# Fused two-layer graph kernel for N=8192: masked-softmax attention, spectral diffusion and two residual layer norms in raw Bass

A Trainium2 kernel in raw Bass, reviewed for correctness before it was run.

## The reference

~~~python
import numpy as np
import jax
import jax.numpy as jnp
def _softmax(x, axis=-1):
    return jax.nn.softmax(x, axis=axis)
def _gelu(x):
    return jax.nn.gelu(x, approximate=True)
def _silu(x):
    return jax.nn.silu(x)
def _sigmoid(x):
    return jax.nn.sigmoid(x)
def _layernorm(x, axis=-1, eps=1e-5):
    m = jnp.mean(x, axis=axis, keepdims=True)
    v = jnp.var(x, axis=axis, keepdims=True)
    return (x - m) / jnp.sqrt(v + eps)
def _scatter_add(tgt, idx, src, axis=0):
    return tgt.at[idx].add(src)
def _segment_sum(src, seg, n):
    return jax.ops.segment_sum(src, seg, n)
kernel_name = 'mk_adj_resnorm_d2_adj_128_a2e952'
def setup_inputs(seed: int = 0):
    np.random.seed(seed)
    _w = jnp.asarray
    def _rec_inputs():
        import jax
        import jax.numpy as jnp
        _gk = jax.random.key(seed)
        x = -0.000929 + 1 * jax.random.normal(jax.random.fold_in(_gk, 1), (8192, 128), jnp.float32)
        _a = jax.random.bernoulli(jax.random.fold_in(_gk, 2), 0.000976562, (8192, 8192))
        _af = _a.astype(jnp.float32)
        adj = _af
        return x, adj
    x, adj = _rec_inputs()
    def _L0_gnn_setup():
        import jax, jax.numpy as jnp
        import numpy as np
        N, EMB, HID = (8192, 128, 128)
        key = jax.random.key(seed)
        k1, k2, k3, k4, k5, k6, k7, k8 = jax.random.split(key, 8)
        inlayer = jax.random.normal(k1, (N, EMB), dtype=jnp.float32)
        inlayer2 = jax.random.normal(k2, (N, 2 * EMB), dtype=jnp.float32)
        adj_mat = jax.random.randint(k3, (N, N), 0, 2).astype(jnp.float32)
        W1 = jax.random.normal(k4, (HID, 2 * EMB), dtype=jnp.float32) / np.sqrt(2 * EMB)
        w2 = jax.random.normal(k5, (HID,), dtype=jnp.float32) / np.sqrt(HID)
        b2 = jax.random.normal(k6, (), dtype=jnp.float32) * 0.01
        w3 = jax.random.normal(k7, (HID,), dtype=jnp.float32) / np.sqrt(HID)
        b3 = jax.random.normal(k8, (), dtype=jnp.float32) * 0.01
        return {'inlayer': inlayer, 'inlayer2': inlayer2, 'adj_mat': adj_mat, 'W1': W1, 'w2': w2, 'b2': b2, 'w3': w3, 'b3': b3}
    _L0_gnn_all = _L0_gnn_setup()
    _L0_gnn_in = {k: v for k, v in _L0_gnn_all.items() if k in ('inlayer2', 'W1', 'w2', 'b2', 'w3', 'b3', )}
    del _L0_gnn_all
    def _L1_gnn_setup():
        import jax, jax.numpy as jnp
        import numpy as np
        V0, V1, C = (64, 128, 128)
        V = V0 * V1
        key = jax.random.key(seed)
        ks = jax.random.split(key, 8)
        x = jax.random.normal(ks[0], (V, C), dtype=jnp.float32)
        edge_index = jax.random.randint(ks[1], (2, 100), 0, V)
        L = jnp.zeros((2, 2), dtype=jnp.float32)
        mass = jax.random.uniform(ks[2], (V,), dtype=jnp.float32) + 0.5
        evals0 = jax.random.uniform(ks[3], (V0,), dtype=jnp.float32) * 2.0
        evals1 = jax.random.uniform(ks[4], (V1,), dtype=jnp.float32) * 2.0
        evecs = jax.random.normal(ks[5], (V, V), dtype=jnp.float32) / np.float32(np.sqrt(V))
        diffusion_time = jax.random.uniform(ks[6], (2, C), dtype=jnp.float32)
        return {'x': x, 'edge_index': edge_index, 'L': L, 'mass': mass, 'evals0': evals0, 'evals1': evals1, 'evecs': evecs, 'diffusion_time': diffusion_time}
    _L1_gnn_all = _L1_gnn_setup()
    _L1_gnn_in = {k: v for k, v in _L1_gnn_all.items() if k in ('edge_index', 'L', 'mass', 'evals0', 'evals1', 'diffusion_time', )}
    del _L1_gnn_all
    return {
        "x": x,
        "adj": adj,
        "L0_gnn_inlayer2": _L0_gnn_in["inlayer2"],
        "L0_gnn_W1": _L0_gnn_in["W1"],
        "L0_gnn_w2": _L0_gnn_in["w2"],
        "L0_gnn_b2": _L0_gnn_in["b2"],
        "L0_gnn_w3": _L0_gnn_in["w3"],
        "L0_gnn_b3": _L0_gnn_in["b3"],
        "L1_gnn_edge_index": _L1_gnn_in["edge_index"],
        "L1_gnn_L": _L1_gnn_in["L"],
        "L1_gnn_mass": _L1_gnn_in["mass"],
        "L1_gnn_evals0": _L1_gnn_in["evals0"],
        "L1_gnn_evals1": _L1_gnn_in["evals1"],
        "L1_gnn_diffusion_time": _L1_gnn_in["diffusion_time"],
    }
def reference(x, adj, L0_gnn_inlayer2, L0_gnn_W1, L0_gnn_w2, L0_gnn_b2, L0_gnn_w3, L0_gnn_b3, L1_gnn_edge_index, L1_gnn_L, L1_gnn_mass, L1_gnn_evals0, L1_gnn_evals1, L1_gnn_diffusion_time):
    import jax
    import jax.numpy as jnp
    def _L0_gnn_ref(inlayer, inlayer2, adj_mat, W1, w2, b2, w3, b3):
        import jax, jax.numpy as jnp
        import numpy as np
        N, EMB, HID = (8192, 128, 128)
        in_fts = jnp.einsum('ne,he->nh', inlayer2, W1)
        f1 = in_fts @ w2 + b2
        f2 = in_fts @ w3 + b3
        logits = f1[:, None] + f2[None, :]
        logits = adj_mat * logits
        bias_mat = -1000000000.0 * (1.0 - (adj_mat > 0).astype(jnp.float32))
        coefs = jax.nn.softmax(jax.nn.leaky_relu(logits, 0.01) + bias_mat, axis=1)
        vals = coefs @ inlayer
        return vals
    def _L1_gnn_ref(x, edge_index, L, mass, evals0, evals1, evecs, diffusion_time):
        import jax, jax.numpy as jnp
        import numpy as np
        V0, V1, C = (64, 128, 128)
        V = V0 * V1
        x_spec = evecs.T @ (x * mass[:, None])
        e0 = jnp.exp(-evals0[:, None] * diffusion_time[0][None, :])
        e1 = jnp.exp(-evals1[:, None] * diffusion_time[1][None, :])
        diffusion_coefs = (e0[:, None, :] * e1[None, :, :]).reshape(V0 * V1, C)
        x_diffuse = evecs @ (diffusion_coefs * x_spec)
        return x_diffuse
    x = _layernorm(x + _L0_gnn_ref(x, L0_gnn_inlayer2, adj, L0_gnn_W1, L0_gnn_w2, L0_gnn_b2, L0_gnn_w3, L0_gnn_b3), axis=-1)
    x = _layernorm(x + _L1_gnn_ref(x, L1_gnn_edge_index, L1_gnn_L, L1_gnn_mass, L1_gnn_evals0, L1_gnn_evals1, adj, L1_gnn_diffusion_time), axis=-1)
    return x
_drawn_inputs = setup_inputs
def setup_inputs(seed=0):
    import zlib
    import numpy as np
    out = dict(_drawn_inputs(seed))
    spreads = {'L1_gnn_L': (0.0, 0.1)}
    factors = {}
    for name, (base, spread) in spreads.items():
        noise = np.random.default_rng([zlib.crc32(name.encode()), seed]).standard_normal(out[name].shape)
        drawn = base * np.exp(spread * noise) if base else spread * noise
        out[name] = jnp.asarray(drawn.astype(out[name].dtype))
    for name, factor in factors.items():
        out[name] = (out[name] * factor).astype(out[name].dtype)
    return out
~~~

## The kernel

A first version; none has passed the check yet.

The kernel computes both layers in one launch, reading the fp32 adjacency once and leaving two one-byte copies in DRAM (row-major and transposed) for the diffusion products. Attention is factored into per-column weights and per-row factors, so each row block needs only two 0/1 masks multiplied against precomputed tables. Wide fp32 operands are split into an fp16 high part and an fp16 remainder, placed side by side as moving columns and recombined after PSUM. Five engine programs run in hand-synchronised loops with rings for adjacency chunks, pieces and slabs.

~~~python
import concourse.bass as bass
from concourse import mybir
from contextlib import ExitStack
P = 128
def build(nc, adj, x, in2T, W1, w23, b23, mass_t, evals0, evals1, dt_rows, out):
    fp32, bf16, fp16 = mybir.dt.float32, mybir.dt.bfloat16, mybir.dt.float16
    fp8, u8 = mybir.dt.float8e4, mybir.dt.uint8
    ALU, ACT, AX = mybir.AluOpType, mybir.ActivationFunctionType, mybir.AxisListType
    N, C = x.shape
    EMB2 = in2T.shape[0]
    KE = EMB2 // P
    T = N // P
    BT = 8
    BW = BT * P
    NB = T // BT
    CB = 2
    CW = CB * BW
    NCH = N // CW
    HB = NB // 2
    Z = 2 * (C + 1)
    ZL = C + 1
    LO = 2.0 ** 11
    ZS = 2.0 ** 6
    YS = 2.0 ** 8
    GS = 2.0 ** -2
    EPS = 1e-5
    SLOPE = 0.01
    G = NB
    PI = 8
    NPC = T // PI
    RING = 4
    adjT8 = nc.dram_tensor("adjT8", (T, P, T * P), u8, kind="Internal").ap()
    adj8 = nc.dram_tensor("adj8", (G, P, T, BW), u8, kind="Internal").ap()
    x1_d = nc.dram_tensor("x1_d", (T, P, C), fp32, kind="Internal").ap()
    x_t = x.rearrange("(t p) c -> t p c", p=P)
    out_t = out.rearrange("(t p) c -> t p c", p=P)
    adj_t = adj.rearrange("(t p) j -> t p j", p=P)
    ctx = ExitStack()
    with ctx:
        def sb(name, shape, dt):
            return ctx.enter_context(nc.sbuf_tensor(name, shape, dt))
        def sem(name):
            return ctx.enter_context(nc.semaphore(name))
        f2_region = sb("f2_region", [P, N * 4], u8)
        f2row = f2_region[:, :].bitcast(fp32)
        piece = f2_region[:, :].bitcast(fp8).rearrange("p (r t j) -> p r t j", r=RING, t=PI)
        piece_b = f2_region[:, :].rearrange("p (r t j) -> p r t j", r=RING, t=PI)
        z_region = sb("z_region", [P, T * 2 * Z * 2], u8)
        z = z_region[:, :].bitcast(fp16).rearrange("p (t m c) -> p t m c", m=2, c=Z)
        in2 = z_region[:, 0:KE * N * 4].bitcast(fp32).rearrange("p (k n) -> p k n", k=KE)
        z2 = z_region[:, 0:T * 2 * C * 2].bitcast(fp16).rearrange("p (t c) -> p t c", t=T)
        slab_b = z_region[:, N * 4:N * 4 + RING * N].rearrange("p (r j) -> p r j", r=RING)
        slab = z_region[:, N * 4:N * 4 + RING * N].bitcast(fp8).rearrange("p (r j) -> p r j", r=RING)
        y_region = sb("y_region", [P, T * 2 * C * 2], u8)
        y = y_region[:, :].bitcast(fp16).rearrange("p (t c) -> p t c", t=T)
        x_all = y_region[:, :].bitcast(fp32).rearrange("p (t c) -> p t c", t=T)
        a_ring = sb("a_ring", [P, NCH, CW], bf16)
        wide = sb("wide", [P, 3, CW], bf16)
        spos = wide[:, 0, :]
        labels = wide[:, 1:3, :]
        wide_f = [wide[:, k, :].bitcast(fp32).rearrange("p (t c) -> p t c", t=BT) for k in range(3)]
        labT = sb("labT", [P, 2, BW], bf16)
        m_pos = sb("m_pos", [P, 2, BW], bf16)
        m_neg = sb("m_neg", [P, 2, BW], bf16)
        aT_half = sb("aT_half", [P, 2, HB * BW], u8)
        aN_half = sb("aN_half", [P, 2, HB * BW], u8)
        ident = sb("ident", [P, P], bf16)
        inv_n = sb("inv_n", [P, P], fp32)
        w1s = sb("w1s", [P, EMB2], fp32)
        w23s = sb("w23s", [P, 2], fp32)
        b23s = sb("b23s", [P, 2], fp32)
        v23 = sb("v23", [P, KE, 2], fp32)
        v3rep = sb("v3rep", [P, KE, P], fp32)
        f1 = sb("f1", [P, T], fp32)
        nf1 = sb("nf1", [P, T], fp32)
        f2 = sb("f2", [P, T], fp32)
        top = sb("top", [P, 4], fp32)
        F2 = sb("F2", [P, 1], fp32)
        tmp_a = sb("tmp_a", [P, T], fp32)
        tmp_b = sb("tmp_b", [P, T], fp32)
        row_pos = sb("row_pos", [P, 2, T], fp32)
        row_neg = sb("row_neg", [P, 2, T], fp32)
        wj = sb("wj", [P, 2, T], fp32)
        mass = sb("mass", [P, T], fp32)
        xmean = sb("xmean", [P, C], fp32)
        eps = sb("eps", [P, 1], fp32)
        ev0 = sb("ev0", [P, T], fp32)
        ev1 = sb("ev1", [P, 1], fp32)
        dts = sb("dts", [P, 2, C], fp32)
        e1 = sb("e1", [P, C], fp32)
        xt = sb("xt", [P, 2, C], fp32)
        u = sb("u", [P, ZL], fp32)
        col = sb("col", [P, 4], fp32)
        tt = sb("tt", [P, C], fp32)
        st = sb("st", [P, 6], fp32)
        mv = sb("mv", [P, 2], fp32)
        sd = sb("sd", [P, 1], fp32)
        x1 = sb("x1", [P, 2, C], fp32)
        ym = sb("ym", [P, C], fp32)
        bank = [ctx.enter_context(nc.psum_tensor(f"bank{k}", [P, 512], fp32)) for k in range(8)]
        tp = [bank[4 + k][:, :].bitcast(bf16) for k in range(4)]
        def acc(ib_par, m):
            return bank[2 * ib_par + m][:, 0:Z]
        weights_loaded, consts_loaded, in2_loaded, x_loaded = map(sem, (
            "weights_loaded", "consts_loaded", "in2_loaded", "x_loaded"))
        ident_step, ones_ready = sem("ident_step"), sem("ones_ready")
        v_summed, v_ready, fcol_summed, frow_summed, frow_ready, mean_summed, mean_ready = map(sem, (
            "v_summed", "v_ready", "fcol_summed", "frow_summed", "frow_ready", "mean_summed", "mean_ready"))
        dve_prep, act_prep = sem("dve_prep"), sem("act_prep")
        zt_ready, zhi_ready, zd_ready, zlo_ready = map(sem, ("zt_ready", "zhi_ready", "zd_ready", "zlo_ready"))
        adj_loaded = [sem(f"adj_loaded{k}") for k in range(NCH)]
        spos_ready, labels_ready, transposed, labT_ready, aT_ready, masks_ready, multiplied = map(sem, (
            "spos_ready", "labels_ready", "transposed", "labT_ready", "aT_ready", "masks_ready", "multiplied"))
        aN_ready = sem("aN_ready")
        aT_stored = [sem(f"aT_stored{k}") for k in range(2)]
        aN_stored = [sem(f"aN_stored{k}") for k in range(2)]
        xt_loaded = [sem(f"xt_loaded{k}") for k in range(2)]
        x1_stored = [sem(f"x1_stored{k}") for k in range(2)]
        fin, sd_ready, y_step = sem("fin"), sem("sd_ready"), sem("y_step")
        piece_loaded = [sem(f"piece_loaded{k}") for k in range(RING)]
        piece_used = sem("piece_used")
        lo_ready, spec_step, e_arg_ready, e_ready, zh2_ready, z2_ready = map(sem, (
            "lo_ready", "spec_step", "e_arg_ready", "e_ready", "zh2_ready", "z2_ready"))
        slab_loaded = [sem(f"slab_loaded{k}") for k in range(RING)]
        rows_done, lo3_ready, fin3, sd3_ready = map(sem, ("rows_done", "lo3_ready", "fin3", "sd3_ready"))
        xr_loaded = [sem(f"xr_loaded{k}") for k in range(2)]
        out_stored = [sem(f"out_stored{k}") for k in range(2)]
        FIN = 13
        FIN3 = 6
        SPEC = 4
        YST = 3
        block = ctx.enter_context(nc.Block())
        def ab(t, shape):
            return t.to_broadcast(shape)
        waits_passed = {n: sem(f"waits_passed_{n}") for n in ("sp", "pool", "dve", "pe")}
        def passed(eng, name):
            eng.sem_inc(waits_passed[name], 1)
        @block.sync
        def _(sp):
            sp.dma_start(w1s[:, :], W1).then_inc(weights_loaded, 16)
            sp.dma_start(w23s[:, :], w23).then_inc(weights_loaded, 16)
            sp.dma_start(b23s[:, :], b23.partition_broadcast(P)).then_inc(weights_loaded, 16)
            sp.dma_start(in2, in2T.rearrange("(k p) n -> p k n", p=P)).then_inc(in2_loaded, 16)
            sp.dma_start(x_all, x.rearrange("(t p) c -> p t c", p=P)).then_inc(x_loaded, 16)
            sp.dma_start(mass[:, :], mass_t).then_inc(consts_loaded, 16)
            sp.dma_start(ev0[:, :], evals0.partition_broadcast(P)).then_inc(consts_loaded, 16)
            sp.dma_start(ev1[:, :], evals1).then_inc(consts_loaded, 16)
            sp.dma_start(dts[:, :, :], dt_rows.partition_broadcast(P)).then_inc(consts_loaded, 16)
            def x1_store(ib, par):
                sp.wait_ge(fin, FIN * ib + FIN)
                passed(sp, "sp")
                sp.dma_start(x1_d[ib], x1[:, par, :]).then_inc(x1_stored[par], 16)
            def row_block(ib, par, first):
                if not first:
                    sp.wait_ge(fin, FIN * (ib - 2) + 9)
                passed(sp, "sp")
                sp.dma_start(xt[:, par, :], x_t[ib]).then_inc(xt_loaded[par], 16)
                for h in range(2):
                    sp.wait_ge(aN_ready, NCH * ib + NCH // 2 * (h + 1))
                    passed(sp, "sp")
                    sp.dma_start(adj8[h * HB:(h + 1) * HB, :, ib].rearrange("g p j -> p g j"),
                                 aN_half[:, h, :].rearrange("p (g j) -> p g j", g=HB)
                                 ).then_inc(aN_stored[h], 16)
                    sp.wait_ge(aT_ready, NB * ib + HB * (h + 1))
                    passed(sp, "sp")
                    sp.dma_start(adjT8[ib, :, h * HB * BW:(h + 1) * HB * BW],
                                 aT_half[:, h, :]).then_inc(aT_stored[h], 16)
                    if h == 0 and not (first and par == 0):
                        x1_store(ib - 1, 1 - par)
            row_block(0, 0, True)
            row_block(1, 1, True)
            with sp.Fori(1, T // 2) as q:
                for par in range(2):
                    row_block(2 * q + par, par, False)
            x1_store(T - 1, 1)
            for h in range(2):
                sp.wait_ge(aN_stored[h], 16 * T)
            sp.wait_ge(spos_ready, NCH * T)
            def load_piece(g, k, reuse):
                if reuse:
                    sp.wait_ge(piece_used, NPC * g + k - RING + 1)
                passed(sp, "sp")
                sp.dma_start(piece_b[:, k % RING], adj8[g, :, k * PI:(k + 1) * PI, :]
                             ).then_inc(piece_loaded[k % RING], 16)
            for k in range(NPC):
                load_piece(0, k, k >= RING)
            with sp.Fori(1, G) as g:
                for k in range(NPC):
                    load_piece(g, k, True)
            for h in range(2):
                sp.wait_ge(aT_stored[h], 16 * T)
                sp.wait_ge(x1_stored[h], 16 * (T // 2))
            sp.wait_ge(multiplied, NB * T)
            def out_store(ib, par):
                sp.wait_ge(fin3, FIN3 * ib + FIN3)
                passed(sp, "sp")
                sp.dma_start(out_t[ib], x1[:, par, :]).then_inc(out_stored[par], 16)
            def load_slab(ib, k, first):
                if not first:
                    sp.wait_ge(rows_done, ib - RING + 1)
                passed(sp, "sp")
                sp.dma_start(slab_b[:, k, :], adjT8[ib]).then_inc(slab_loaded[k], 16)
            def load_x1(ib, par, first):
                if not first:
                    sp.wait_ge(fin3, FIN3 * (ib - 2) + 2)
                passed(sp, "sp")
                sp.dma_start(xt[:, par, :], x1_d[ib]).then_inc(xr_loaded[par], 16)
            sp.wait_ge(fin, FIN * T)
            for k in range(RING):
                load_slab(k, k, True)
            for k in range(2):
                load_x1(k, k, True)
            with sp.Fori(0, T // RING - 1) as q:
                for k in range(RING):
                    ib = RING * q + k
                    out_store(ib, k % 2)
                    load_x1(ib + 2, k % 2, False)
                    load_slab(ib + RING, k, False)
            for k in range(RING):
                ib = T - RING + k
                out_store(ib, k % 2)
                if k < 2:
                    load_x1(ib + 2, k % 2, False)
            for par in range(2):
                sp.wait_ge(out_stored[par], 16 * (T // 2))
        @block.gpsimd
        def _(pool):
            pool.memset(ident[:, :], 0.0).then_inc(ident_step, 1)
            pool.memset(inv_n[:, :], 1.0 / N).then_inc(ones_ready, 1)
            pool.memset(eps[:, :], EPS).then_inc(ones_ready, 1)
            pool.wait_ge(ident_step, 1)
            pool.affine_select(out=ident[:, :], in_=ident[:, :], compare_op=ALU.not_equal, fill=1.0,
                               base=0, pattern=[[-1, P]], channel_multiplier=1).then_inc(ident_step, 1)
            def load(ib, c):
                pool.dma_start(a_ring[:, c, :], adj_t[ib, :, c * CW:(c + 1) * CW]).then_inc(adj_loaded[c], 16)
            def pack(ib, c, reuse):
                pool.wait_ge(adj_loaded[c], 16 * ib + 16)
                if reuse and c % 2 == 0:
                    pool.wait_ge(aN_stored[c // 2], 16 * ib)
                passed(pool, "pool")
                dst = aN_half[:, c // 2, (c % 2) * CW:(c % 2 + 1) * CW].bitcast(fp8)
                pool.tensor_copy(dst, a_ring[:, c, :], saturate=False).then_inc(aN_ready, 1)
            def reload(ib, c):
                pool.wait_ge(aN_ready, NCH * ib + c + 1)
                pool.wait_ge(labels_ready, NCH * ib + c + 1)
                load(ib + 1, c)
            def y_of(ib, par, first=False):
                if not first:
                    pool.wait_ge(y_step, YST * ib)
                pool.wait_ge(fin, FIN * ib + FIN)
                pool.tensor_tensor(ym[:, :], x1[:, par, :], ab(mass[:, bass.ds(ib, 1)], [P, C]), ALU.mult
                                   ).then_inc(y_step, 1)
                pool.wait_ge(y_step, YST * ib + 1)
                pool.tensor_copy(y[:, ib, 0:C], ym[:, :]
                                 ).then_inc(y_step, 1)
                pool.wait_ge(y_step, YST * ib + 2)
                pool.tensor_tensor(y[:, ib, C:2 * C], ym[:, :], y[:, ib, 0:C], ALU.subtract
                                   ).then_inc(y_step, 1)
            def row_block(ib, par, first, last):
                for c in range(NCH):
                    pack(ib, c, not (first and par == 0))
                    if not last:
                        reload(ib, c)
                    if c == 2 and not (first and par == 0):
                        y_of(ib - 1, 1 - par, first)
            for c in range(NCH):
                load(0, c)
            pool.wait_ge(consts_loaded, 64)
            pool.wait_ge(zlo_ready, 2 * NB)
            pool.wait_ge(mean_ready, 1)
            row_block(0, 0, True, False)
            row_block(1, 1, True, False)
            with pool.Fori(1, T // 2 - 1) as q:
                for par in range(2):
                    row_block(2 * q + par, par, False, False)
            row_block(T - 2, 0, False, False)
            row_block(T - 1, 1, False, True)
            y_of(T - 1, 1)
        @block.scalar
        def _(act):
            act.wait_ge(weights_loaded, 48)
            for s in range(N // 512):
                act.wait_ge(frow_summed, s + 1)
                act.activation(f2row[:, s * 512:(s + 1) * 512], bank[4 + s % 4][:, :], ACT.Identity,
                               bias=b23s[:, 1:2]).then_inc(frow_ready, 1)
            act.wait_ge(dve_prep, 10)
            act.activation(row_pos[:, 0, :], tmp_a[:, :], ACT.Exp, scale=1.0 - SLOPE).then_inc(act_prep, 1)
            act.activation(row_neg[:, 0, :], tmp_b[:, :], ACT.Exp, scale=SLOPE - 1.0).then_inc(act_prep, 1)
            act.activation(wj[:, 0, :], f2[:, :], ACT.Exp).then_inc(act_prep, 1)
            act.activation(wj[:, 1, :], f2[:, :], ACT.Exp, scale=SLOPE).then_inc(act_prep, 1)
            act.wait_ge(consts_loaded, 64)
            act.wait_ge(dve_prep, 12)
            act.activation(e1[:, :], e1[:, :], ACT.Exp, scale=-1.0).then_inc(act_prep, 1)
            for n in range(2 * NB):
                m, h = n % 2, n // 2
                act.wait_ge(zt_ready, n + 1)
                act.activation(z[:, h * BT:(h + 1) * BT, m, 0:C], wide_f[m], ACT.Copy).then_inc(zhi_ready, 1)
                act.wait_ge(zd_ready, n + 1)
                act.activation(z[:, h * BT:(h + 1) * BT, m, ZL:ZL + C], wide_f[m], ACT.Copy, scale=LO
                               ).then_inc(zlo_ready, 1)
            def bank_out(ib, b, first):
                n = NB * ib + b
                act.wait_ge(transposed, n + 1)
                if not (first and b < 2):
                    act.wait_ge(masks_ready, n - 1)
                if not first and b % HB == 0:
                    act.wait_ge(aT_stored[b // HB], 16 * ib)
                act.activation(labT[:, b % 2, :], tp[b % 4], ACT.Copy).then_inc(labT_ready, 1)
                dst = aT_half[:, b // HB, (b % HB) * BW:(b % HB + 1) * BW].bitcast(fp8)
                act.activation(dst, tp[b % 4], ACT.Sign, saturate=False).then_inc(aT_ready, 1)
            def deviation(ib):
                act.wait_ge(fin, FIN * ib + 11)
                act.activation(sd[:, :], mv[:, 1:2], ACT.Sqrt, bias=eps[:, :]).then_inc(sd_ready, 1)
            def row_block(ib, first):
                for b in range(NB):
                    bank_out(ib, b, first)
                    if b == 2 and not first:
                        deviation(ib - 1)
            act.wait_ge(ones_ready, 2)
            row_block(0, True)
            with act.Fori(1, T) as ib:
                row_block(ib, False)
            deviation(T - 1)
            def group(g, par, first):
                act.wait_ge(piece_used, NPC * g + NPC)
                if not first:
                    act.wait_ge(spec_step, SPEC * g)
                for k in range(4):
                    act.activation(wide_f[0][:, 2 * k:2 * k + 2, :],
                                   bank[4 * par + k][:, :].rearrange("p (t c) -> p t c", t=2)[:, :, C:2 * C],
                                   ACT.Copy, scale=1.0 / (LO * YS)).then_inc(lo_ready, 1)
                act.wait_ge(e_arg_ready, g + 1)
                act.activation(wide_f[1], wide_f[1], ACT.Exp, scale=-1.0).then_inc(e_ready, 1)
                act.wait_ge(spec_step, SPEC * g + 3)
                act.activation(z2[:, bass.ds(g * BT, BT), 0:C], wide_f[0], ACT.Copy, scale=GS
                               ).then_inc(zh2_ready, 1)
                act.wait_ge(spec_step, SPEC * g + 4)
                act.activation(z2[:, bass.ds(g * BT, BT), C:2 * C], wide_f[2], ACT.Copy, scale=LO
                               ).then_inc(z2_ready, 1)
            for par in range(2):
                group(par, par, par == 0)
            with act.Fori(1, G // 2) as q:
                for par in range(2):
                    group(2 * q + par, par, False)
            def finish(ib, k):
                act.wait_ge(rows_done, ib + 1)
                act.activation(u[:, 0:C], bank[k][:, C:2 * C], ACT.Copy, scale=1.0 / (LO * GS)
                               ).then_inc(lo3_ready, 1)
                act.wait_ge(fin3, FIN3 * ib + 4)
                act.activation(sd[:, :], mv[:, 1:2], ACT.Sqrt, bias=eps[:, :]).then_inc(sd3_ready, 1)
            for k in range(RING):
                finish(k, k)
            with act.Fori(1, T // RING) as q:
                for k in range(RING):
                    finish(RING * q + k, k)
        @block.vector
        def _(dve):
            dve.wait_ge(v_summed, 1)
            dve.tensor_copy(v23[:, :, :], bank[1][:, 0:2 * KE].rearrange("p (k w) -> p k w", k=KE)
                            ).then_inc(v_ready, 1)
            for k in range(KE):
                dve.tensor_copy(v3rep[:, k, :], ab(bank[1][:, 2 * k + 1:2 * k + 2], [P, P])).then_inc(v_ready, 1)
            dve.wait_ge(weights_loaded, 48)
            dve.wait_ge(fcol_summed, 1)
            fc = bank[0][:, 0:2 * T].rearrange("p (t w) -> p t w", w=2)
            dve.tensor_scalar(f1[:, :], fc[:, :, 0], b23s[:, 0:1], None, ALU.add).then_inc(dve_prep, 1)
            dve.tensor_scalar(f2[:, :], fc[:, :, 1], b23s[:, 1:2], None, ALU.add).then_inc(dve_prep, 1)
            for k in range(4):
                dve.wait_ge(frow_ready, 4 * k + 4)
                dve.reduce_max(top[:, k:k + 1], f2row[:, k * 2048:(k + 1) * 2048], axis=AX.X).then_inc(dve_prep, 1)
            dve.wait_ge(dve_prep, 6)
            dve.reduce_max(F2[:, :], top[:, :], axis=AX.X).then_inc(dve_prep, 1)
            dve.wait_ge(dve_prep, 7)
            dve.tensor_scalar(tmp_a[:, :], f1[:, :], F2[:, :], 0.0, ALU.add, ALU.min).then_inc(dve_prep, 1)
            dve.tensor_scalar(tmp_b[:, :], f1[:, :], F2[:, :], 0.0, ALU.add, ALU.max).then_inc(dve_prep, 1)
            dve.tensor_scalar(f2[:, :], f2[:, :], F2[:, :], None, ALU.subtract).then_inc(dve_prep, 1)
            dve.tensor_scalar(nf1[:, :], f1[:, :], -1.0, None, ALU.mult).then_inc(dve_prep, 1)
            dve.wait_ge(consts_loaded, 64)
            dve.tensor_scalar(e1[:, :], dts[:, 1, :], ev1[:, :], None, ALU.mult).then_inc(dve_prep, 1)
            dve.tensor_scalar(mass[:, :], mass[:, :], YS, None, ALU.mult).then_inc(dve_prep, 1)
            dve.wait_ge(mean_summed, 1)
            dve.tensor_copy(xmean[:, :], bank[2][:, 0:C]).then_inc(mean_ready, 1)
            dve.wait_ge(act_prep, 4)
            for r in (row_pos, row_neg):
                dve.tensor_scalar(r[:, 1, :], r[:, 0, :], 1.0 / (ZS * LO), None, ALU.mult).then_inc(dve_prep, 1)
            dve.tensor_scalar(wj[:, :, :], wj[:, :, :], ZS, None, ALU.mult).then_inc(dve_prep, 1)
            dve.wait_ge(dve_prep, 16)
            for r in (row_pos, row_neg):
                dve.tensor_scalar(r[:, 0, :], r[:, 0, :], 1.0 / ZS, None, ALU.mult).then_inc(dve_prep, 1)
            for m in range(2):
                dve.tensor_copy(z[:, :, m, C], wj[:, m, :]).then_inc(dve_prep, 1)
            dve.wait_ge(dve_prep, 20)
            for m, d in enumerate((tmp_a, tmp_b)):
                dve.tensor_tensor(d[:, :], wj[:, m, :], z[:, :, m, C], ALU.subtract).then_inc(dve_prep, 1)
            dve.wait_ge(dve_prep, 22)
            for m, d in enumerate((tmp_a, tmp_b)):
                dve.tensor_scalar(z[:, :, m, C + ZL], d[:, :], LO, None, ALU.mult).then_inc(dve_prep, 1)
            dve.wait_ge(x_loaded, 16)
            def table_product(n):
                m, h = n % 2, n // 2
                if n >= 2:
                    dve.wait_ge(zlo_ready, n - 1)
                dve.tensor_tensor(wide_f[m], x_all[:, h * BT:(h + 1) * BT, :],
                                  wj[:, m, h * BT:(h + 1) * BT].unsqueeze(2).to_broadcast([P, BT, C]),
                                  ALU.mult).then_inc(zt_ready, 1)
            def table_rest(n):
                m, h = n % 2, n // 2
                dve.wait_ge(zhi_ready, n + 1)
                dve.tensor_tensor(wide_f[m], wide_f[m], z[:, h * BT:(h + 1) * BT, m, 0:C], ALU.subtract
                                  ).then_inc(zd_ready, 1)
            table_product(0)
            for n in range(2 * NB):
                if n + 1 < 2 * NB:
                    table_product(n + 1)
                table_rest(n)
            dve.wait_ge(zlo_ready, 2 * NB)
            def label(ib, c, fresh):
                n = NCH * ib + c
                if not (fresh and c == 0):
                    dve.wait_ge(labels_ready, n)
                dve.tensor_scalar(spos, f2row[:, c * CW:(c + 1) * CW], nf1[:, bass.ds(ib, 1)], 1.0,
                                  ALU.is_gt, ALU.add).then_inc(spos_ready, 1)
                dve.wait_ge(spos_ready, n + 1)
                dve.wait_ge(adj_loaded[c], 16 * ib + 16)
                if not (fresh and c < 2):
                    dve.wait_ge(transposed, 2 * n - 2)
                dve.tensor_tensor(labels[:, c % 2, :], spos, a_ring[:, c, :], ALU.mult).then_inc(labels_ready, 1)
            def masks(ib, b, fresh):
                n = NB * ib + b
                dve.wait_ge(labT_ready, n + 1)
                if not (fresh and b < 2):
                    dve.wait_ge(multiplied, n - 1)
                dve.tensor_scalar(m_pos[:, b % 2, :], labT[:, b % 2, :], 2.0, None, ALU.is_equal)
                dve.tensor_scalar(m_neg[:, b % 2, :], labT[:, b % 2, :], 1.0, None, ALU.is_equal
                                  ).then_inc(masks_ready, 1)
            def attend(ib, par):
                n = FIN * ib
                pos, neg = acc(par, 0), acc(par, 1)
                one = bass.ds(ib, 1)
                dve.wait_ge(multiplied, NB * ib + NB)
                dve.tensor_scalar(u[:, :], pos[:, 0:ZL], row_pos[:, 0, one], None, ALU.mult).then_inc(fin, 1)
                dve.wait_ge(fin, n + 1)
                dve.scalar_tensor_tensor(u[:, :], pos[:, ZL:Z], row_pos[:, 1, one], u[:, :], ALU.mult, ALU.add
                                         ).then_inc(fin, 1)
                dve.wait_ge(fin, n + 2)
                dve.scalar_tensor_tensor(u[:, :], neg[:, 0:ZL], row_neg[:, 0, one], u[:, :], ALU.mult, ALU.add
                                         ).then_inc(fin, 1)
                dve.wait_ge(fin, n + 3)
                dve.scalar_tensor_tensor(u[:, :], neg[:, ZL:Z], row_neg[:, 1, one], u[:, :], ALU.mult, ALU.add
                                         ).then_inc(fin, 1)
                dve.wait_ge(fin, n + 4)
                dve.tensor_scalar(col[:, 0:1], u[:, C:ZL], 0.0, None, ALU.is_le).then_inc(fin, 1)
                dve.wait_ge(fin, n + 5)
                dve.tensor_tensor(col[:, 1:2], u[:, C:ZL], col[:, 0:1], ALU.add).then_inc(fin, 1)
                dve.wait_ge(fin, n + 6)
                dve.reciprocal(col[:, 2:3], col[:, 1:2]).then_inc(fin, 1)
                dve.scalar_tensor_tensor(tt[:, :], xmean[:, :], col[:, 0:1], u[:, 0:C], ALU.mult, ALU.add
                                         ).then_inc(fin, 1)
                dve.wait_ge(fin, n + 8)
                dve.wait_ge(xt_loaded[par], 8 * (ib - par) + 16)
                dve.scalar_tensor_tensor(tt[:, :], tt[:, :], col[:, 2:3], xt[:, par, :], ALU.mult, ALU.add
                                         ).then_inc(fin, 1)
                dve.wait_ge(fin, n + 9)
                dve.bn_stats(st[:, :], tt[:, :]).then_inc(fin, 1)
                dve.wait_ge(fin, n + 10)
                passed(dve, "dve")
                dve.bn_aggr(mv[:, :], st[:, :]).then_inc(fin, 1)
            def normalize(ib, par, reuse):
                n = FIN * ib
                dve.wait_ge(sd_ready, ib + 1)
                dve.reciprocal(col[:, 3:4], sd[:, :]).then_inc(fin, 1)
                dve.wait_ge(fin, n + 12)
                if reuse:
                    dve.wait_ge(x1_stored[par], 8 * (ib - par))
                    dve.wait_ge(y_step, YST * ib - 2 * YST + 1)
                dve.tensor_scalar(x1[:, par, :], tt[:, :], mv[:, 0:1], col[:, 3:4], ALU.subtract, ALU.mult
                                  ).then_inc(fin, 1)
            def row_block(ib, par, fresh, last, tail, reuse):
                for b in range(NB):
                    masks(ib, b, fresh)
                    if tail and b == 1:
                        attend(ib - 1, 1 - par)
                    if tail and b == 2:
                        normalize(ib - 1, 1 - par, reuse)
                    if b % 2:
                        c = (b + 1) // 2 + 1
                        if c < NCH:
                            label(ib, c, fresh)
                        elif not last:
                            label(ib + 1, c - NCH, False)
            label(0, 0, True)
            label(0, 1, True)
            row_block(0, 0, True, False, False, False)
            row_block(1, 1, False, False, True, False)
            row_block(2, 0, False, False, True, False)
            row_block(3, 1, False, False, True, True)
            with dve.Fori(2, T // 2 - 1) as q:
                for par in range(2):
                    row_block(2 * q + par, par, False, False, True, True)
            row_block(T - 2, 0, False, False, True, True)
            row_block(T - 1, 1, False, True, True, True)
            attend(T - 1, 1)
            normalize(T - 1, 1, True)
            def spectrum(g, par, first):
                n = SPEC * g
                if not first:
                    dve.wait_ge(z2_ready, g)
                dve.tensor_tensor(wide_f[1], dts[:, 0, :].unsqueeze(1).to_broadcast([P, BT, C]),
                                  ev0[:, bass.ds(g * BT, BT)].unsqueeze(2).to_broadcast([P, BT, C]), ALU.mult
                                  ).then_inc(e_arg_ready, 1)
                for k in range(4):
                    dve.wait_ge(lo_ready, 4 * g + k + 1)
                    last = dve.scalar_tensor_tensor(
                        wide_f[0][:, 2 * k:2 * k + 2, :],
                        bank[4 * par + k][:, :].rearrange("p (t c) -> p t c", t=2)[:, :, 0:C], 1.0 / YS,
                        wide_f[0][:, 2 * k:2 * k + 2, :], ALU.mult, ALU.add)
                last.then_inc(spec_step, 1)
                dve.wait_ge(spec_step, n + 1)
                dve.tensor_tensor(wide_f[0], wide_f[0], e1[:, :].unsqueeze(1).to_broadcast([P, BT, C]), ALU.mult
                                  ).then_inc(spec_step, 1)
                dve.wait_ge(spec_step, n + 2)
                dve.wait_ge(e_ready, g + 1)
                dve.tensor_tensor(wide_f[0], wide_f[0], wide_f[1], ALU.mult).then_inc(spec_step, 1)
                dve.wait_ge(spec_step, n + 3)
                dve.wait_ge(zh2_ready, g + 1)
                dve.scalar_tensor_tensor(wide_f[2], wide_f[0], GS, z2[:, bass.ds(g * BT, BT), 0:C],
                                         ALU.mult, ALU.subtract).then_inc(spec_step, 1)
            dve.wait_ge(act_prep, 5)
            spectrum(0, 0, True)
            spectrum(1, 1, False)
            with dve.Fori(1, G // 2) as q:
                for par in range(2):
                    spectrum(2 * q + par, par, False)
            def rows(ib, k, first):
                n, par = FIN3 * ib, k % 2
                if not (first and k == 0):
                    dve.wait_ge(fin3, n)
                dve.wait_ge(lo3_ready, ib + 1)
                dve.scalar_tensor_tensor(tt[:, :], bank[k][:, 0:C], 1.0 / GS, u[:, 0:C], ALU.mult, ALU.add
                                         ).then_inc(fin3, 1)
                dve.wait_ge(fin3, n + 1)
                dve.wait_ge(xr_loaded[par], 8 * (ib - par) + 16)
                dve.tensor_tensor(tt[:, :], tt[:, :], xt[:, par, :], ALU.add).then_inc(fin3, 1)
                dve.wait_ge(fin3, n + 2)
                dve.bn_stats(st[:, :], tt[:, :]).then_inc(fin3, 1)
                dve.wait_ge(fin3, n + 3)
                passed(dve, "dve")
                dve.bn_aggr(mv[:, :], st[:, :]).then_inc(fin3, 1)
                dve.wait_ge(sd3_ready, ib + 1)
                dve.reciprocal(col[:, 3:4], sd[:, :]).then_inc(fin3, 1)
                dve.wait_ge(fin3, n + 5)
                if not (first and k < 2):
                    dve.wait_ge(out_stored[par], 8 * (ib - par))
                dve.tensor_scalar(x1[:, par, :], tt[:, :], mv[:, 0:1], col[:, 3:4], ALU.subtract, ALU.mult
                                  ).then_inc(fin3, 1)
            for par in range(2):
                dve.wait_ge(x1_stored[par], 16 * (T // 2))
            dve.wait_ge(y_step, YST * T)
            for k in range(RING):
                rows(k, k, True)
            with dve.Fori(1, T // RING) as q:
                for k in range(RING):
                    rows(RING * q + k, k, False)
        @block.tensor
        def _(pe):
            pe.wait_ge(weights_loaded, 48)
            for k in range(KE):
                last = pe.matmul(bank[1][:, 2 * k:2 * k + 2], w1s[:, k * P:(k + 1) * P], w23s[:, :],
                                 start=True, stop=True)
            last.then_inc(v_summed, 1)
            pe.wait_ge(v_ready, 1 + KE)
            pe.wait_ge(in2_loaded, 16)
            for s in range(N // 512):
                if s >= 4:
                    pe.wait_ge(frow_ready, s - 3)
                for k in range(KE):
                    last = pe.matmul(bank[4 + s % 4][:, :], v3rep[:, k, :], in2[:, k, s * 512:(s + 1) * 512],
                                     start=(k == 0), stop=(k == KE - 1))
                last.then_inc(frow_summed, 1)
            for t in range(T):
                for k in range(KE):
                    last = pe.matmul(bank[0][:, 2 * t:2 * t + 2], in2[:, k, t * P:(t + 1) * P], v23[:, k, :],
                                     start=(k == 0), stop=(k == KE - 1))
            last.then_inc(fcol_summed, 1)
            pe.wait_ge(x_loaded, 16)
            pe.wait_ge(ones_ready, 2)
            for t in range(T):
                last = pe.matmul(bank[2][:, 0:C], inv_n[:, :], x_all[:, t, :], start=(t == 0), stop=(t == T - 1))
            last.then_inc(mean_summed, 1)
            def transposes(ib, b, fresh):
                n = NB * ib + b
                if b % CB == 0:
                    pe.wait_ge(labels_ready, NCH * ib + b // CB + 1)
                if not (fresh and b < 4):
                    pe.wait_ge(aT_ready, n - 3)
                for k in range(BT):
                    at = (b % CB) * BW + k * P
                    last = pe.transpose(tp[b % 4][:, k * P:(k + 1) * P],
                                        labels[:, b // CB % 2, at:at + P], ident[:, :])
                last.then_inc(transposed, 1)
            def products(ib, b, par, reuse):
                n = NB * ib + b
                pe.wait_ge(masks_ready, n + 1)
                if reuse and b == 0:
                    pe.wait_ge(fin, FIN * ib - 2 * FIN + 4)
                for k in range(BT):
                    t = b * BT + k
                    for m, mask in enumerate((m_pos, m_neg)):
                        last = pe.matmul(acc(par, m), mask[:, b % 2, k * P:(k + 1) * P], z[:, t, m, :],
                                         start=(t == 0), stop=(t == T - 1))
                last.then_inc(multiplied, 1)
            def row_block(ib, par, fresh, last, reuse):
                for b in range(NB):
                    if b + 2 < NB:
                        transposes(ib, b + 2, fresh)
                    elif not last:
                        transposes(ib + 1, b + 2 - NB, False)
                    products(ib, b, par, reuse)
            pe.wait_ge(ident_step, 2)
            pe.wait_ge(frow_ready, N // 512)
            transposes(0, 0, True)
            transposes(0, 1, True)
            pe.wait_ge(mean_ready, 1)
            pe.wait_ge(dve_prep, 24)
            pe.wait_ge(zlo_ready, 2 * NB)
            row_block(0, 0, True, False, False)
            row_block(1, 1, False, False, False)
            with pe.Fori(1, T // 2 - 1) as q:
                for par in range(2):
                    row_block(2 * q + par, par, False, False, True)
            row_block(T - 2, 0, False, False, True)
            row_block(T - 1, 1, False, True, True)
            def group(g, par, first):
                if first and par == 0:
                    pe.wait_ge(fin, FIN * T - FIN - FIN + 4)
                    pe.wait_ge(y_step, YST * (T - 1))
                if first and par == 1:
                    pe.wait_ge(fin, FIN * T)
                if not first:
                    pe.wait_ge(spec_step, SPEC * g - 2 * SPEC + 1)
                for k in range(NPC):
                    pe.wait_ge(piece_loaded[k % RING], 32 * g + 16 * (k // RING) + 16)
                    if first and par == 0 and k == NPC - 1:
                        pe.wait_ge(y_step, YST * T)
                    passed(pe, "pe")
                    for r in range(PI):
                        it = k * PI + r
                        for jt in range(BT):
                            last = pe.matmul(bank[4 * par + jt // 2][:, (jt % 2) * 2 * C:(jt % 2 + 1) * 2 * C],
                                             piece[:, k % RING, r, jt * P:(jt + 1) * P], y[:, it, :],
                                             start=(it == 0 and jt % 2 == 0), stop=(it == T - 1),
                                             skip_group_check=True)
                    last.then_inc(piece_used, 1)
            group(0, 0, True)
            group(1, 1, True)
            with pe.Fori(1, G // 2) as q:
                for par in range(2):
                    group(2 * q + par, par, False)
            def rows(ib, k, first):
                pe.wait_ge(slab_loaded[k], (4 * (ib - k)) + 16)
                if not first:
                    pe.wait_ge(fin3, FIN3 * ib - RING * FIN3 + 1)
                passed(pe, "pe")
                for t in range(T):
                    last = pe.matmul(bank[k][:, 0:2 * C], slab[:, k, t * P:(t + 1) * P], z2[:, t, :],
                                     start=(t == 0), stop=(t == T - 1))
                last.then_inc(rows_done, 1)
            pe.wait_ge(z2_ready, G)
            for k in range(RING):
                rows(k, k, True)
            with pe.Fori(1, T // RING) as q:
                for k in range(RING):
                    rows(RING * q + k, k, False)
def kernel(**inputs):
    import numpy as np
    import concourse.bacc as bacc
    from concourse import mybir as mb
    from concourse.bass_utils import run_bass_kernel_spmd as run
    nc = bacc.Bacc("TRN2", target_bir_lowering=False, num_devices=1)
    a = {k: np.asarray(v) for k, v in inputs.items()}
    n = a["x"].shape[0]
    laid_out = {
        "adj": a["adj"],
        "x": a["x"],
        "in2T": a["L0_gnn_inlayer2"].T,
        "W1": a["L0_gnn_W1"],
        "w23": np.stack([a["L0_gnn_w2"], a["L0_gnn_w3"]], axis=1),
        "b23": np.stack([a["L0_gnn_b2"], a["L0_gnn_b3"]]).reshape(2),
        "mass_t": a["L1_gnn_mass"].reshape(n // P, P).T,
        "evals0": a["L1_gnn_evals0"],
        "evals1": a["L1_gnn_evals1"].reshape(P, 1),
        "dt_rows": a["L1_gnn_diffusion_time"],
    }
    arrays, args = {}, []
    for name, v in laid_out.items():
        v = np.ascontiguousarray(v)
        arrays[f"in_{name}"] = v
        args.append(nc.dram_tensor(f"in_{name}", v.shape, mb.dt.from_np(v.dtype), kind="ExternalInput").ap())
    out = nc.dram_tensor("out_0", a["x"].shape, mb.dt.float32, kind="ExternalOutput").ap()
    build(nc, *args, out)
    r = run(nc, [arrays], core_ids=[0])
    return r.results[0]["out_0"]
~~~

## The check

The check is the build for the chip, then a run in the instruction-level simulator with its race detector on. The run must end, and the outputs must be finite and agree with the reference within bounds. The ways it can end:

A. it passes
B. a data race: two accesses to the same memory (SBUF, PSUM or DRAM) that nothing orders, a PSUM bank conflict among them
C. a semaphore race: a wait that different increments can meet, or an increment or clear that is not ordered with a wait and can change what the wait sees
D. deadlock or hang: instructions wait on each other for ever, whether the build finds the cycle, the simulator stops, or the run times out
E. NaN or inf turns up in an output or on the way
F. wrong values: finite, but they differ from the reference by more than the check allows
G. a read of memory that was never written or still holds another tile's data, or an access out of bounds
H. the build refuses the kernel: no space, an operand or instruction that the hardware rules do not allow, or a check of the builder such as low-precision accumulation
I. the chip stops the program with an error

## The review, before the run

**Space.** The large SBUF tensors sum to about 189 KB per partition and the small ones to about 12 KB, which fits. All eight PSUM banks are used, each 2 KiB. There are about 70 semaphores.

**Aliases.**
- `in2` and `z` share bytes. DVE waits `fcol_summed` before its first `z` write, and that follows every PE read of `in2`.
- `x_all` and `y` share bytes. Pool waits `zlo_ready` 16 and `mean_ready` before any `y` write.
- `piece` over `f2row`: SP waits `spos_ready` 256.
- Slabs over `z`: SP waits `multiplied` 512. `z2` ends at byte 32768, where the slabs begin.
- `wide_f` over `spos` and `labels`: the last transposes are ordered before reuse by `labT_ready`.

**Main loop counts.**
- A label waits `transposed >= 2n-2`, exactly the two blocks of label n-2.
- PE waits `aT_ready >= n-3` for a transpose bank.
- `masks` waits `multiplied >= n-1`.
- `products` waits `FIN*(ib-2)+4`, the last PSUM read in `attend`. `attend` plus `normalize` make 13 increments, as `FIN` says.
- `xt_loaded` is `8*(ib-par)+16`, one load per parity.
- `y_of` makes three steps, and `normalize` waits for the first step of ib-2.
- Each DMA semaphore's next transfer is held until its waiters have passed.
- No cycle was found: labels run two chunks ahead, and `x1_store(ib-1)` waits on work DVE does at b=2.

**Phase change.** Group 0 writes banks 0–3, while its own wait, `FIN * T - FIN - FIN + 4`, covers only banks 0 and 1. Banks 2 and 3 are still safe. SP runs `x1_store(T - 1, 1)`, which waits `fin` 832, before it loads the first piece, and PE waits on that piece. Group 1 overwrites the transpose banks after `fin` 832, which follows ACT's last Sign through `sd_ready`.

**PSUM.** Two groups share each bank, and only the even one has `start`. The Trainium skill's page "PSUM — Partial Sum Buffer" allows this: one clear covers the bank, and the odd group's first matmul overwrites. In `group`, ACT reads a bank's remainder columns before DVE reads its high columns, ordered per bank by `lo_ready`.

**Last phase.** `FIN3` is 6 and the code makes six increments. The slab waits `4*(ib-k)+16`, `rows_done` and `out_stored` all match their producers. Loads cover blocks 0–63 exactly.

**Layouts and special rows.** Both adjacency copies index correctly. A row without neighbours takes `xmean` through `col[:, 0:1]`.

**Numerics, the least trusted place.** Three tables are split.
- `z`: the remainder is stored with `scale=LO`, and `row_pos[:, 1, :]` carries `1/(ZS*LO)`. Consistent.
- `z2`: stored with `scale=LO`, recovered with `1.0 / (LO * GS)`. Consistent.
- `y`: the remainder is stored by `pool.tensor_tensor(y[:, ib, C:2 * C], ym[:, :], y[:, ib, 0:C], ALU.subtract)`. No factor LO is applied there, and `mass` carries only YS. `group` nevertheless recovers it with `scale=1.0 / (LO * YS)`.

The correction therefore arrives 2048 times too small. `x_spec` is effectively built from `y` rounded once to fp16.

For values near one, half an ulp is up to 2^-11. Over a normal input the rms relative error is about 2e-4. The sums average it without shrinking the ratio, and the second norm turns it into about 2e-4 rms on unit-scale outputs. The worst of a million elements is near 1e-3.

The result stays finite and plausible, so nothing stops earlier. A loose bound would pass it. A bound that justifies two-part fp16 splits everywhere probably would not.

**Lesser doubts.** Builder acceptance is unproven for `saturate=False` on a copy and an activation, fp8 stationary against fp16 moving, and register-indexed scalar operands. The `waits_passed` increments have no waiter and look harmless.

Chances: A 0.28, B 0.06, C 0.05, D 0.04, E 0.02, F 0.44, G 0.02, H 0.08, I 0.01.

Forecast: F.

## The result

The version passed the check.

## Why

The pass covers the ordering as far as the simulator's race detector sees it. For the numbers it shows only that the error fits the bounds.

**Scale factors.** Three tables are split into an fp16 value and an fp16 remainder. For `z`, the remainder is stored with `scale=LO`, and `row_pos[:, 1, :]` and `row_neg[:, 1, :]` divide by `ZS * LO`. For `z2`, `scale=LO` meets `scale=1.0 / (LO * GS)`.

For `y` the scales do not match. `pool.tensor_tensor(y[:, ib, C:2 * C], ym[:, :], y[:, ib, 0:C], ALU.subtract)` applies no LO, yet `group` reads with `scale=1.0 / (LO * YS)`. Only 1/2048 of the correction arrives, so the first diffusion product carries plain fp16 rounding of `y`.

That costs at most 2^-11 relative per element, about 2e-4 rms. The adjacency is 0/1 and exact in fp8, and the coefficients are at most one. An average row or column has about eight entries, so nothing amplifies the error much. It reaches the final norm at about the same relative size, and the check accepted it.

The same slip on a high part would not be small. Dropping `1.0 / YS` in `spectrum` would scale that term by 256.

**First group after attention.** PE's own wait, `FIN * T - FIN - FIN + 4`, frees banks 0 and 1 only. Banks 2 and 3 still hold the last block's sums until DVE has read them. SP runs `x1_store(T - 1, 1)`, which waits `fin` 13·64 = 832, before it issues any piece load, and PE waits `piece_loaded`. Moving the loads ahead of that store would let PE overwrite banks 2 and 3 too early.

**Two groups in one bank.** In `group`, `start=(it == 0 and jt % 2 == 0)` clears a bank once, and the odd tile's first matmul overwrites because its bits are clear. A `start` on the odd tile as well would clear the even tile's bits and lose its first product. The Trainium skill's page "PSUM — Partial Sum Buffer" describes both cases.

**Two readers of one bank.** ACT reads the remainder columns, then DVE reads the high columns after `dve.wait_ge(lo_ready, 4 * g + k + 1)`. Waiting one count less could put both engines on one bank. PE reuses the banks two groups later, after `SPEC * g - 2 * SPEC + 1`, an increment that follows DVE's reads of all four banks.

**Rings.** Each piece slot is loaded twice per group. PE waits `32 * g + 16 * (k // RING) + 16`, and SP refills after `NPC * g + k - RING + 1`. The last piece covers `y` block 63, so PE waits `YST * T` before it; the earlier pieces use blocks 0 to 55, which the group's first wait, `YST * (T - 1)`, already covers.

**Shared bytes.** `z2` fills bytes 0 to 32768 of `z_region` and the slabs start at `N * 4` = 32768. SP waits `multiplied` 512 before the slabs overwrite `z`.

**Softmax.** The row shift is the leaky value of `f1 + F2`, with `F2` the column maximum, so every exponent is at most zero, up to the rounding between `f2` and `f2row`, which separate matmuls compute. A sign misjudged near zero is harmless because both branches agree there. A row without neighbours has sum zero. `ALU.is_le` then sets the divisor to one and adds `xmean`, which matches the reference's uniform softmax.

**Not settled.** The bounds and the measured error are not shown, so the margin is unknown. A version with the factor restored was not run.

## On a chip

The Trainium skill's page "ScalarE: Activation LUTs" measures `exp` off by up to 165 ULP for inputs in [1, 2) and computes up to 187 over [-10, 10], about 2e-5 relative, which is far below the fp16 rounding of `y`. Nothing shown settles timing, or fp8 stationary data against fp16 moving data, on a chip.

## The review in hindsight

The review found a real scale mismatch and worked out its size, about 2e-4 rms and near 1e-3 at worst. It then went wrong at "A bound that justifies two-part fp16 splits everywhere probably would not." This took the code's care over precision as evidence about the check's bounds. No line of the kernel or of the check states a bound, so the splits say nothing about it.

The review's own figures were the better guide. The lost part is a remainder below 2^-11 of its value, it passes through sums of about eight terms, and the output is normalised to unit scale. A finite result that close to the reference deserved more weight on A than on F.

The ordering work was sound. In particular, the review saw that banks 2 and 3 are protected through SP's `x1_store(T - 1, 1)` and the piece semaphore. The builder doubts, `saturate=False` and mixed operand types, were raised at 0.08, and the build accepted them.

## What to carry to other kernels

When a value is split into a high part and a remainder, compare the factor at the store with the factor at the recovery for each table separately. A remainder recovered too small costs at most the rounding of the high part. A remainder recovered too large by such a factor can add an error as large as the value, and a mismatch on the high part changes the value itself. Carry the error through to the output before calling it a failure, and do not infer a check's bound from how much precision the code tries to keep.
